# A change to a kernel

A Trainium2 kernel in raw Bass. Each change is traced through the code before it is run; then its result is given, and at the end why.

## The inputs

From the reference program:

~~~python
kernel_name = 'mk_seq_preln_d1_jaxref_r8_c5e590'
~~~

The reference program's inputs, by name, type and shape:

~~~text
L0_attn_x: float32 [8, 256, 256]
L0_attn_wq: float32 [256, 16, 128]
L0_attn_wk: float32 [256, 16, 128]
L0_attn_wv: float32 [256, 16, 128]
L0_attn_wo: float32 [16, 128, 256]
L0_ffn_gate_w: float32 [8, 256]
L0_ffn_w1: float32 [8, 256, 176]
L0_ffn_w3: float32 [8, 256, 176]
L0_ffn_w2: float32 [8, 176, 256]
L0_ffn_sw1: float32 [256, 352]
L0_ffn_sw3: float32 [256, 352]
L0_ffn_sw2: float32 [352, 256]
~~~

## The kernel

This version passes the check below. Parts that the changes do not touch are left out, as marked.

~~~python
from contextlib import ExitStack
import itertools
import numpy as np
import concourse.bass as bass
from concourse import mybir
F32 = mybir.dt.float32
F32R = mybir.dt.float32r
I32 = mybir.dt.int32
ALU = mybir.AluOpType
ACT = mybir.ActivationFunctionType
AX = mybir.AxisListType
P = 128
B, S, D = 8, 256, 256
N, H = 16, 128
DC = D // P
# ... lines 16 to 19 left out
E, I = 8, 176
SI = 2 * I
UW = 2 * I
# ... lines 23 to 48 left out
XSLOTS = 4
ESLOTS, NEAR = 12, 4
YSLOTS = 8
RP = 8
RAW = 1
# ... lines 54 to 56 left out
def build(nc, x, wq, wk, wv, wo, gate_w, w1, w3, w2, sw1, sw3, sw2, cos_t, sin_t, mask_t, ident_t,
          order_t, base_t, own_t, route_t, plan_t, zero_t, out):
    ctx = ExitStack()
    with ctx:
# ... lines 61 to 135 left out
        before, behind = (route[:, a * E * E:(a + 1) * E * E].rearrange("p (i j) -> p i j", i=E) for a in range(2))
# ... lines 137 to 168 left out
        bank = [ctx.enter_context(nc.psum_tensor(f"bank{a}", [P, 512], F32)) for a in range(8)]
# ... lines 170 to 223 left out
        qk_ps = sem("qk_ps")
        rope_mul = sem("rope_mul")
# ... lines 226 to 243 left out
        rstd2_done = sem("rstd2_done")
        xn2_done = sem("xn2_done")
# ... lines 246 to 321 left out
        def add_output(n):
            src = wo[n:n + 2].rearrange("n h d -> h n d")
            add_piece([(lambda t: t.rearrange("p (n d) -> p n d", n=2), src)],
                      [(lambda t: t.rearrange("p (n d) -> p n d", n=2), wos(0)[:, n:n + 2], wos(1)[:, n:n + 2])])
        add_pair(0, 0)
        add_values(0)
        add_pair(0, 1)
        for g in range(1, G):
            add_pair(g, 0)
            add_values(g)
            add_output((g - 1) * GH)
            add_pair(g, 1)
            add_output((g - 1) * GH + 2)
        add_output(N - GH)
        add_output(N - 2)
        def pieces_for(what, h):
            at = 3 * DC + 4 * DC * (h // GH)
            if what == "output":
                late = h // GH == G - 1
                return at + (1 if late else 5) if h % GH < 2 else at + (2 if late else 8)
            if what == "values":
                return at + 3 + h % GH
            return at + (2 if h % GH < 2 else 7)
        NATT = len(pieces)
        kept_at = []
        def add_kept(loads, width, places):
            pair = len(kept_at) % 2
            parts = [stage[:, RAW + 2 * pair + b, :].bitcast(F32R)[:, 0:width] for b in range(2)]
            add_piece(loads, [(lambda t: t[:, 0:width], parts[0], parts[1])])
            kept_at.append([(stage[0:r, RAW + 2 * pair + b, at:at + n], w_d[a, q:q + r, to:to + n])
                            for b, at, n, r, a, q, to in places])
        for u in range(2):
            for c in range(DC):
                add_kept([(lambda t: t[:, 0:UW], (sw1, sw3)[u][c * P:(c + 1) * P])], UW,
                         [(b, 0, UW, P, 0, 0, b * US + (u * DC + c) * UW) for b in range(2)])
        for n in range(0, SB, 2):
            loads, places = [], []
            for k in range(min(2, SB - n)):
                r = min(P, SI - (n + k) * P)
                loads.append((lambda t, r=r, k=k: t[0:r, k * D:(k + 1) * D], sw2[(n + k) * P:(n + k) * P + r, :]))
                places += [(b, k * D, D, r, b, 0, ends[b] + (n + k) * D) for b in range(2)]
            add_kept(loads, len(loads) * D, places)
        for e in range(E):
            for c in range(DC):
                rc = slice(c * P, (c + 1) * P)
                add_kept([(lambda t: t[:, 0:I], w1[e][rc]), (lambda t: t[:, I:UW], w3[e][rc])], UW,
                         [(b, 0, UW, P, 1, 0, e * UE + (b * DC + c) * UW) for b in range(2)])
            loads, places = [], []
            for k, r in ((0, P), (1, E_TAIL)):
                loads.append((lambda t, r=r, k=k: t[0:r, k * D:(k + 1) * D], w2[e][k * P:k * P + r, :]))
                places += [(b, k * D, D, r, 0, 0, d0 + e * DE + (2 * k + b) * D) for b in range(2)]
            places.append((0, D, D, E_TAIL, 0, 64, d0 + e * DE + 2 * D))
            add_kept(loads, 2 * D, places)
        NP = len(pieces)
        def kept_count(k):
            return sum(16 * len(kept_at[m]) for m in range(k % 2, k + 1, 2))
        def slot_of(n):
            return n % NSTAGE if n < NATT else 0
        def user_before(n):
            return max((m for m in range(n) if slot_of(m) == slot_of(n)), default=None)
        staged_count, total = [], [0] * NSTAGE
        for n, (loads, _) in enumerate(pieces):
            total[slot_of(n)] += 16 * len(loads)
            staged_count.append(total[slot_of(n)])
# ... lines 386 to 392 stand in the diff
                plan.setdefault(where, []).append(n)
            return plan
        plan = split_schedule()
        def split_now(b, h):
            return plan.get((b, h), [])
        def wait(eng, s, value):
            if not isinstance(value, int) or value > 0:
                eng.wait_ge(s, value)
        def rope_sum(eng, h):
            a = h % 2
            eng.tensor_tensor(roped[:, a], rope_cos[:, a], rope_sin[:, a], ALU.add).then_inc(rope_add, 1)
        block = ctx.enter_context(nc.Block())
        @block.sync
        def _(sp):
            x_t = x.rearrange("b (t p) d -> p (b t) d", p=P)
            sp.dma_start(resid[:, 0:ST, :], x_t[:, 0:ST, :]).then_inc(x_in, 16)
            sp.dma_start(ident[:, :], ident_t).then_inc(ident_in, 16)
            def rows_in(t):
                if t >= XSLOTS:
                    sp.wait_ge(xs_lo, t - XSLOTS + 1)
                sp.wait_ge(xt_stored, 16 * (t // ST + 1))
                src = xt_d[t // ST][:, t % ST * D:(t % ST + 1) * D].rearrange("p (c s) -> p c s", c=DC)
                sp.dma_start(xs_slot[t % XSLOTS], src).then_inc(xs_in[t % XSLOTS], 16)
            cleared_parts = []
            def clear(k, half):
                wait(sp, cleared, 16 * len(cleared_parts))
                rows, some = slice(k * S, min((k + 1) * S, REGION)), slice(half * E // 2, (half + 1) * E // 2)
                here = xs_d[0:E * REGION, :].rearrange("(e r) d -> e r d", e=E)[some, rows, :]
                zero = zero_t[0:E * S, :].rearrange("(e r) d -> e r d", e=E)[some]
                sp.dma_start(here, zero[:, 0:rows.stop - rows.start, :]).then_inc(cleared, 16)
                cleared_parts.append((k, half))
            def piece_in(n):
                m = user_before(n)
                if m is not None:
                    sp.wait_ge(w_lo[lo_by(m)], lo_count(m + 1, lo_by(m)))
                for view, src in pieces[n][0]:
                    sp.dma_start(view(stage[:, slot_of(n), :]), src).then_inc(staged[slot_of(n)], 16)
            for n in range(NATT):
                piece_in(n)
                if n == 2:
                    for dst, src in ((cosn, cos_t), (sinn, sin_t)):
                        sp.dma_start(dst[:, :], src).then_inc(tables_in, 16)
                if n == 5:
                    sp.dma_start(mask[:, :], mask_t).then_inc(mask_in, 16)
                if n == 13:
                    sp.dma_start(xt2[:, 0:2, :], order_t).then_inc(order_in, 16)
                    sp.dma_start(route[:, :], route_t).then_inc(route_in, 16)
                    sp.dma_start(base[:, :], base_t).then_inc(route_in, 16)
                    sp.dma_start(own[:, :], own_t).then_inc(own_in, 16)
                    with nc.allow_non_contiguous_dma(reason="the router's 2048 weights are transposed"):
                        for c in range(DC):
                            sp.dma_start(gate_t[:, c, :], gate_w[:, c * P:(c + 1) * P].rearrange("e p -> p e")).then_inc(
                                route_in, 16)
                if n in X_AFTER:
                    b = 1 + X_AFTER.index(n)
                    sp.dma_start(resid[:, b * ST:(b + 1) * ST, :], x_t[:, b * ST:(b + 1) * ST, :]).then_inc(
                        x1_in if b == 1 else x_rest_in, 16)
            for lo, hi, part in ((E_TAIL, 64, 2), (E_TAIL, P, 3), (64 + E_TAIL, P, 2)):
                there = w_d[0, lo:hi, d0:d0 + E * DE].rearrange("p (e m) -> p e m", e=E)[:, :, part * D:(part + 1) * D]
                sp.dma_start(there, zero_t[0:(hi - lo) * E, 0:D].rearrange("(p e) d -> p e d", e=E)).then_inc(blank, 16)
            def keep(k):
                sp.wait_ge(w_lo[1], lo_count(NATT + k + 1, 1))
                for part, there in kept_at[k]:
                    sp.dma_start(there, part).then_inc(kept[k % 2], 16)
# ... lines 457 to 471 left out
            def free(g):
                sp.wait_ge(qk_ps, LAST * N + (g + 1) * GH)
# ... lines 474 to 488 left out
            for g in range(G):
# ... lines 490 to 492 left out
                    sp.dma_start(plan_at[0][:, 0:DCONST], plan_t).then_inc(first_plan_in, 16)
                free(g)
                if g == G - 1:
                    sp.wait_ge(rope_mul, B * N)
                    rows_in(1)
                    rows_in(2)
                    rows_in(3)
                if g == 0:
                    part_in(0, 0, d0, ups_in)
                else:
                    lo = max(0, 3 * g - 3)
                    part_in(0, d0 + lo * DE, d0 + min(3 * g, E) * DE, experts_in)
                part_in(1, 2 * g * UE, (2 * g + 2) * UE, experts_in)
                if g == 0:
                    rows_in(0)
            for b in range(2):
                part_in(b, ends[b], ends[b] + (SB - 1) * D, downs_in)
                sp.dma_start(downs_s[b][0:S_TAIL, SB - 1].bitcast(F32),
                             w_d[b, 0:S_TAIL, ends[b] + (SB - 1) * D:ends[b] + SB * D]).then_inc(downs_in, 16)
            sp.wait_ge(first_plan_done, 2)
            sp.wait_ge(scattered, 64 * SEQS)
            for j in range(NEAR):
                tile_in(j)
            sp.wait_ge(max_done[1], B * N)
            sp.dma_start(plan_at[1][:, 0:DCONST], plan_t).then_inc(plan_in, 16)
            for t in range(S1, S1 + XSLOTS):
                rows_in(t)
            for j in range(NEAR, NF):
                tile_in(j)
            sp.wait_ge(cleared, CLEARED)
            sp.wait_ge(scattered, 64 * B)
            sp.wait_ge(plan_done, 2)
            for j in range(NF, NJ):
                tile_in(j)
            def result_in(t):
                src = res_d[t * TOP * P:(t + 1) * TOP * P, :].rearrange("(p c) d -> p (c d)", c=TOP)
                sp.dma_start(back[t], src).then_inc(came[t], 16)
            soon = S1 + XSLOTS + 2
            for t in range(S1 + XSLOTS, soon):
                rows_in(t)
            for n in range(YSLOTS):
                sp.wait_ge(y_out[n], 16 * len(range(n, NJ, YSLOTS)))
            for t in range(NT):
                result_in(t)
                if t % 2 == 1 and soon + t // 2 < NT:
                    rows_in(soon + t // 2)
            out_t = out.rearrange("b (s p) d -> p (b s) d", p=P)
            for t in range(NT):
                if t < BY_POOL:
                    sp.wait_ge(fin_done, t + 1)
                else:
                    sp.wait_ge(ys_add, t + 1)
                sp.dma_start(out_t[:, t:t + 1, :], resid[:, t:t + 1, :]).then_inc(stored, 16)
            sp.wait_ge(stored, 16 * NT)
        @block.tensor
        def _(pe):
            def three(out, lhs, rhs, start, stop, more=False):
                for n, (a, b) in enumerate(((1, 0), (0, 0), (0, 1))):
                    mm = pe.matmul(out, lhs[a], rhs[b], start=start and n == 0, stop=stop and n == 2,
                                   skip_group_check=more)
                return mm
            def transpose_xn(b):
                pe.wait_ge(xn_done, b + 1)
                for c in range(DC):
                    for t in range(ST):
# ... lines 558 to 565 stand in the diff
                            wait_pieces(pe, c + 1)
# ... lines 567 to 573 stand in the diff
                           [wvs(b, g)[:, c] for b in range(2)], c == 0, c == DC - 1)
                if c == DC - 1:
                    mm.then_inc(v_ps, 1)
            def scores(j):
                h, a = j % N, j % 2
                if j < WHOLE:
                    pe.wait_ge(rope_add, j + 1)
                else:
                    pe.wait_ge(qkt_lo, j + 1 - WHOLE)
                pe.matmul(p_s[a][:, 0, 0:P], roped[:, a, 0, 0:P], roped[:, a, 1, 0:P], start=True, stop=True)
                if j < WHOLE:
                    mm = pe.matmul(p_s[a][:, 1, :], roped[:, a, 0, P:2 * P], roped[:, a, 1, :], start=True, stop=True)
                else:
                    mm = three(p_s[a][:, 1, :], [qkt[a][b][:, 0, P:2 * P] for b in range(2)],
                               [qkt[a][b][:, 1, :] for b in range(2)], True, True)
                mm.then_inc(s_ps, 1)
            def transpose_probs(h):
                for k in range(3):
                    mm = pe.transpose(p_t[:, k, :], prob[h % 2][:, k * P:(k + 1) * P], ident[:, :])
                mm.then_inc(pt_ps, 1)
            def attend(h):
                g, cols = h // GH % 2, slice(h % GH * H, (h % GH + 1) * H)
                three(p_o[:, h % 2, :], [vbuf[g][b][:, cols] for b in range(2)],
                      [pts[b][:, :, :] for b in range(2)], True, False)
                pe.matmul(p_o[:, h % 2, P:2 * P], v_late[g][:, cols], pt_late[:, :], start=False,
                          stop=True).then_inc(o_ps, 1)
            def output(h):
                for t in range(ST):
                    mm = three(p_y[:, t, :], [att[h % 2][b][:, t * P:(t + 1) * P] for b in range(2)],
                               [wos(b)[:, h, :] for b in range(2)], h == 0 and t == 0,
                               h == N - 1 and t == ST - 1, more=True)
                mm.then_inc(y_ps, 1)
            def sequence(b):
                j0 = b * N
                soon = int(b is LAST)
                for h in range(12 if b is LAST else N):
                    pe.wait_ge(prob_done, j0 + h + 1)
                    transpose_probs(h)
                    if b is not LAST or h + 2 < N:
                        if b is not FIRST:
                            if h + soon == 6:
                                pe.wait_ge(xt2_cp, b)
                            if h + soon == 7:
# ... lines 617 to 629 stand in the diff
                            return
                        if h % 4 == 0:
                            pe.wait_ge(v_hi, b * 8 + 2 + h // 2)
                        if h % 4 == 2:
                            pe.wait_ge(v_lo, b * 4 + 2 + h // 4)
                        if b is FIRST and h == 0:
                            pe.wait_ge(v_lo, 1)
                        if b is FIRST and h in (0, 1, 4, 5, 8, 9):
                            wait_pieces(pe, pieces_for("values", h))
                        values(unit, h % 2)
                    half_values()
                    if h == 11 and b is not LAST:
                        pe.wait_ge(rope_mul, j0 + 15)
                        transpose_xn(b + 1)
                    if b is not FIRST and h + soon == 5:
                        pe.wait_ge(max_done[1], j0 + h + 3)
                        gate_scores(b, soon)
                    pe.wait_ge(pt_lo, j0 + h + 1)
                    if h % GH == 0:
                        pe.wait_ge(v_lo, b * 4 + h // GH + 1)
                        pe.wait_ge(v_hi, b * 8 + 2 * (h // GH) + 2)
                    attend(h)
                    if b is not FIRST and h + soon == 10:
                        pe.wait_ge(max_done[1], j0 + h + 3)
                        ranks(b, soon)
                    if h >= 1 or b is not FIRST:
                        pe.wait_ge(o_lo, j0 + h)
                        if h == 1:
                            wait(pe, resid_done, b)
                        if b is FIRST and h % 2 == 1:
                            wait_pieces(pe, pieces_for("output", h - 1))
                        output((h - 1) % N)
                    if b is not FIRST and h + soon == 4:
                        pe.wait_ge(max_done[1], j0 + h + 3)
                        turn_rows(b, soon)
            def closing():
                j0 = LAST * N
                def probs(h):
                    pe.wait_ge(prob_done, j0 + h + 1)
                    transpose_probs(h)
                def attended(h):
                    pe.wait_ge(pt_lo, j0 + h + 1)
                    attend(h)
                def finished(h):
                    pe.wait_ge(o_lo, j0 + h + 1)
                    output(h)
                probs(12)
                scores(j0 + 14)
                up_s(0, 0)
                pe.wait_ge(v_lo, B * G)
                pe.wait_ge(v_hi, B * 2 * G)
                attended(12)
                finished(11)
                probs(13)
                up_s(0, 1)
                scores(j0 + 15)
                attended(13)
                finished(12)
                probs(14)
                up_s(1, 0)
                up_s(1, 1)
                attended(14)
                finished(13)
                probs(15)
# ... lines 694 to 699 left out
            def turn_rows(n, a):
                pe.wait_ge(xn2_done, n)
                for t in range(ST):
                    for c in range(DC):
                        mm = pe.transpose(p_turn[a][:, t * DC + c, :], xn2[:, t, c * P:(c + 1) * P], ident[:, :])
                mm.then_inc(xt2_ps, 1)
            def gate_scores(n, a):
                pe.wait_ge(xt2_cp, n)
                for t in range(ST):
                    for c in range(DC):
                        mm = pe.matmul(p_gate[a][:, t, :], xt2[:, t * DC + c, :], gate_t[:, c, :], start=c == 0,
                                       stop=c == DC - 1)
                mm.then_inc(gate_ps, 1)
# ... lines 713 to 718 left out
            def up_s(t, u):
                if u == 0:
                    pe.wait_ge(xs_lo, t + 1)
                    if t == 0:
                        pe.wait_ge(rope_mul, B * N - 1)
# ... lines 724 to 734 left out
                elif t == 0:
                    pe.wait_ge(rope_mul, B * N)
# ... lines 737 to 746 left out
                for c in range(DC):
                    mm = three(p_us(t, u)[:, 0:UW], [xs_t[b][:, t % 2, c, :] for b in range(2)],
                               [ups_s[b][:, u, c, :] for b in range(2)], c == 0, c == DC - 1)
                mm.then_inc(us_ps, 1)
            def turn_s(t):
# ... lines 752 to 760 left out
                for k in range(SB):
                    r = min(P, SI - k * P)
                    mm = pe.transpose(p_as[t % 2][0:r, k, :], acts_s[:, t % 2, k * P:k * P + r], ident[:, :])
                mm.then_inc(as_ps, 1)
            def down_s(t):
# ... lines 766 to 775 left out
                for k in range(SB):
                    r = min(P, SI - k * P)
                    mm = three(p_yy[t % 2][:, 0:D], [act_s[t % 2][b][0:r, k, :] for b in range(2)],
                               [downs_s[b][0:r, k, :] for b in range(2)], k == 0, k == SB - 1)
                mm.then_inc(ys_ps, 1)
            def turn_x(j):
# ... lines 782 to 784 left out
                for c in range(DC):
                    mm = pe.transpose(p_xe[:, c, :], x_slot[j % ESLOTS][:, c * P:(c + 1) * P], ident[:, :])
                mm.then_inc(xe_ps, 1)
            def up_e(j, e):
# ... lines 789 to 795 left out
                for c in range(DC):
                    mm = three(p_ue[j % 2][:, 0:UW], [xe_t[b][:, j % 2, c, :] for b in range(2)],
                               [ups_e[b][:, bass.ds(e, 1), c, :] for b in range(2)], c == 0, c == DC - 1)
                mm.then_inc(ue_ps, 1)
            def turn_e(j):
                pe.wait_ge(acts_e_done, j + 1)
                for k in range(2):
                    mm = pe.transpose(p_as[j % 2][:, k, :], acts_e[:, j % 2, k * P:(k + 1) * P], ident[:, :])
                mm.then_inc(ae_ps, 1)
# ... lines 805 to 835 left out
            project(0, first=True)
            project(1)
# ... lines 838 to 842 left out
            for h in range(2):
                scores(h)
                pe.wait_ge(rope_mul, h + 1)
                wait_pieces(pe, 6)
                project(h + 2)
# ... lines 848 to 850 left out
            sequence(FIRST)
# ... lines 852 to 906 left out
        def _(dve):
# ... lines 908 to 912 left out
                op.then_inc(w_lo[0], 1)
            def norm_stats(b):
                for t in range(ST):
                    op = nc.vector.bn_stats(stats[:, t, :], resid[:, b * ST + t, :])
                op.then_inc(stats_done, 1)
            def norm_mv(b):
                dve.wait_ge(stats_done, b + 1)
                for t in range(ST):
                    op = nc.vector.bn_aggr(mv[:, t, :], stats[:, t, :])
                op.then_inc(mv_done, 1)
            def norm_x(b):
                dve.wait_ge(rstd_done, b + 1)
                for t in range(ST):
                    op = nc.vector.tensor_scalar(xn[:, t, :], resid[:, b * ST + t, :], mv[:, t, 0:1],
                                                 rstd[:, t:t + 1], ALU.subtract, ALU.mult)
                    if b is FIRST and t == 0:
                        op.then_inc(first_xn, 1)
                op.then_inc(xn_done, 1)
            def rope_cosines(h):
                a = h % 2
                c = cosn[:, None, :].to_broadcast([P, 2, S])
                nc.vector.tensor_tensor(rope_cos[:, a], p_qk[a][:, :, :], c, ALU.mult)
            def rope_sines(h):
                a = h % 2
                for lo, hi in ((0, 64), (64, 0)):
                    sn = sinn[lo:lo + 64, None, :].to_broadcast([64, 2, S])
                    op = nc.vector.tensor_tensor(rope_sin[lo:lo + 64, a], p_qk[a][hi:hi + 64, :, :], sn,
                                                 ALU.mult)
                op.then_inc(rope_mul, 1)
            def mask_and_max(h):
                a = h % 2
                for t, cols, keys, m in ((0, slice(0, P), slice(0, P), slice(P, 2 * P)),
                                         (1, slice(P, 3 * P), slice(0, S), slice(0, S))):
                    nc.vector.tensor_tensor_reduce(prob[a][:, cols], p_s[a][:, t, keys], mask[:, m], -SCALE, BIG,
                                                   ALU.add, ALU.min, bias[:, a, t:t + 1]).then_inc(max_done[t], 1)
            def invert(h):
                nc.vector.reciprocal(rinv[:, h % 2, :], rsum[:, h % 2, :]).then_inc(inv_done, 1)
            def value_lo(g):
                v = vbuf[g % 2]
                nc.vector.tensor_tensor(v[1][:, :], p_v[:, :], v[0][:, :], ALU.subtract).then_inc(v_lo, 1)
            def probs_lo():
                nc.vector.tensor_tensor(pts[1][:, :, :], p_t[:, 0:2, :], pts[0][:, :, :],
                                        ALU.subtract).then_inc(pt_lo, 1)
            def att_lo(h):
                a = h % 2
                nc.vector.tensor_tensor(att[a][1][:, :], p_o[:, a, :], att[a][0][:, :],
                                        ALU.subtract).then_inc(o_lo, 1)
            def xnt_low(b):
                dve.wait_ge(xnt_hi, b + 1)
                nc.vector.tensor_tensor(xnt[1][:, :, :], p_qk[0][:, :, :], xnt[0][:, :, :],
                                        ALU.subtract).then_inc(xnt_lo, 1)
            def sequence(b):
                j0 = b * N
                soon = int(b is LAST)
                for h in range(12 if b is LAST else N):
                    dve.wait_ge(pt_hi, j0 + h + 1)
                    probs_lo()
                    if b is not LAST or h + 1 < N:
                        dve.wait_ge(exp_done[1], j0 + h + 2)
                        invert((h + 1) % N)
                    if b is not LAST or h + 2 < N:
                        dve.wait_ge(s_ps, j0 + h + 3)
                        mask_and_max((h + 2) % N)
                    if b is not LAST or h + 4 < N:
# ... lines 977 to 982 stand in the diff
                    if h == 11 and b is not LAST:
                        xnt_low(b + 1)
                    if h % 4 == 1 and (b is not LAST or h < 12):
                        dve.wait_ge(v_hi, b * 8 + 3 + h // 2)
                        value_lo((h // GH + 1) % G)
                    dve.wait_ge(o_hi, j0 + h + 1)
                    att_lo(h)
                    if h == 0 and b is not FIRST:
                        residual(b - 1)
                    if b is not FIRST:
# ... lines 993 to 1008 stand in the diff
                            places(b, soon)
                        if h + soon == 11:
                            reduce_both(b)
                    if b is not LAST:
                        if h == 4:
                            if b is FIRST:
                                dve.wait_ge(x1_in, 16)
                            else:
                                dve.wait_ge(x_rest_in, 16 * (B - 2))
# ... lines 1018 to 1025 stand in the diff
            def closing():
                j0 = LAST * N
                def probs_then_inverse(h):
                    dve.wait_ge(pt_hi, j0 + h + 1)
                    probs_lo()
                    if h + 1 < N:
                        dve.wait_ge(exp_done[1], j0 + h + 2)
                        invert(h + 1)
                def biggest(h):
                    dve.wait_ge(s_ps, j0 + h + 1)
                    mask_and_max(h)
                def attended(h):
                    dve.wait_ge(o_hi, j0 + h + 1)
                    att_lo(h)
                probs_then_inverse(12)
                dve.wait_ge(rope_mul, B * N)
                dve.wait_ge(rope_add, B * N - 1)
                rope_sum(nc.vector, N - 1)
                biggest(14)
                plan_tiles(0, 0)
                attended(12)
                plan_tiles(0, 1)
                probs_then_inverse(13)
                rows_low(1)
                biggest(15)
                plan_tiles(0, 2)
                plan_tiles(0, 3)
                attended(13)
                rows_low(2)
                probs_then_inverse(14)
                plan_tiles(0, 4)
                plan_tiles(0, 5)
                plan_tiles(0, 6)
                attended(14)
                rows_low(3)
                probs_then_inverse(15)
                nc.vector.memset(acts_e[:, :, I:], 0.0)
                mult_s(0)
                attended(15)
                mult_s(1)
            def residual(b):
                dve.wait_ge(y_ps, b * N + N)
                here = resid[:, bass.ds(b * ST, ST), :]
                nc.vector.tensor_tensor(here, here, p_y[:, :, :], ALU.add).then_inc(resid_done, 1)
            def rows_stats(n, b):
                dve.wait_ge(resid_done, n)
                for t in range(ST):
                    op = nc.vector.bn_stats(stats[:, t, :], resid[:, bass.ds(b * ST + t, 1), :])
                op.then_inc(stats2_done, 1)
            def rows_mv(n):
                dve.wait_ge(stats2_done, n)
                for t in range(ST):
                    op = nc.vector.bn_aggr(mv[:, t, :], stats[:, t, :])
                op.then_inc(mv2_done, 1)
            def row_norm(b, t):
                return nc.vector.tensor_scalar(xn2[:, t:t + 1, 0:D], resid[:, bass.ds(b * ST + t, 1), :], mv[:, t, 0:1],
                                               rstd[:, t:t + 1], ALU.subtract, ALU.mult)
            def rows_norm(n, b):
                dve.wait_ge(rstd2_done, n)
                row_norm(b, 0)
                row_norm(b, 1).then_inc(xn2_done, 1)
            def compare(n):
                dve.wait_ge(logit_done, n)
                scores = pair[:, 1, :].rearrange("p (t e) -> p t e", t=ST)
                for t in range(ST):
                    op = nc.vector.tensor_tensor(above[:, t], scores[:, t, None, :].to_broadcast([P, E, E]),
                                                 scores[:, t, :, None].to_broadcast([P, E, E]), ALU.is_gt)
                op.then_inc(above_done, 1)
# ... lines 1094 to 1223 left out
            norm_x(0)
# ... lines 1225 to 1230 left out
            def rope(h):
                dve.wait_ge(qk_ps, h + 1)
# ... lines 1233 to 1239 left out
            dve.wait_ge(rope_mul, 1)
# ... lines 1241 to 1245 left out
            dve.wait_ge(qk_ps, 3)
# ... lines 1247 to 1255 left out
            sequence(FIRST)
# ... lines 1257 to 1272 left out
            for j in range(NJ):
# ... lines 1274 to 1285 left out
                if j == TURN - 1:
                    rows_norm(B, LAST)
                if j == GATE + 1:
                    compare(B)
# ... lines 1290 to 1321 left out
        def _(act):
# ... lines 1323 to 1352 left out
            def sequence(b):
                j0 = b * N
                soon = int(b is LAST)
                for h in range(12 if b is LAST else N):
# ... lines 1357 to 1376 left out
                    if b is not FIRST:
                        if h + soon == 4:
                            rows_turned(b, soon)
                        if h + soon == 5:
                            logits(b, soon)
                    for n in split_now(b, h):
                        split_hi(n)
                    if b is FIRST and h == 9:
# ... lines 1385 to 1424 left out
            def rows_high(t):
                act.wait_ge(xs_in[t % XSLOTS], 16 * (t // XSLOTS + 1))
                if t == 0:
                    act.wait_ge(qk_ps, B * N)
# ... lines 1429 to 1458 left out
            def copy_rows():
                act.wait_ge(xn2_done, B)
# ... lines 1461 to 1488 left out
            sequence(FIRST)
# ... lines 1490 to 1538 left out
        def _(pool):
            def rsqrt(ready_sem, step_sem, done_sem, count, n):
                pool.wait_ge(ready_sem, count)
                nc.gpsimd.tensor_scalar(rstd[:, 0:n], mv[:, 0:n, 1], EPS, 1.0, ALU.add, ALU.mult).then_inc(step_sem, 1)
                pool.wait_ge(step_sem, count)
                nc.gpsimd.tensor_tensor(rstd[:, 0:n], rstd[:, 0:n], mhalf[:, 0:n], ALU.pow).then_inc(done_sem, 1)
            def low(h):
                a = h % 2
                nc.gpsimd.tensor_tensor(qkt[a][1][:, :, :], roped[:, a], qkt[a][0][:, :, :],
                                        ALU.subtract).then_inc(qkt_lo, 1)
            def sequence(b):
                j0 = b * N
                soon = int(b is LAST)
                for h in range(13 if b is LAST else N):
                    if b is not LAST or h + 3 < N - 1:
                        pool.wait_ge(rope_mul, j0 + h + 4)
                        pool.wait_ge(s_ps, j0 + h + 2)
                        rope_sum(nc.gpsimd, (h + 3) % N)
                    if b is FIRST and h == 0:
                        split_lo(10)
                        split_lo(11)
                    if b is not FIRST:
                        if h + soon == 9:
                            choose(b)
                        if h + soon == 10:
                            first_place(b)
                        if h + soon == 11:
                            weigh(b)
                        if h + soon == 12:
                            address(b, b - 1)
                        if h == 15:
                            second_place(b)
                    if (b is not LAST or h + 3 < N) and j0 + h + 3 >= WHOLE:
                        pool.wait_ge(qkt_hi, j0 + h + 4 - WHOLE)
                        low((h + 3) % N)
                    if h == 6 and b is not LAST:
                        rsqrt(mv_done, vare_done, rstd_done, b + 2, ST)
                    if b is not FIRST:
                        if h == 0 and b > 1:
                            send(xn2[:, 1, :], 1, 1)
                        if h == 2:
                            wait(pool, scattered, 64 * (b - 1))
                            rsqrt(mv2_done, vare2_done, rstd2_done, b, ST)
                        if h + soon == 5:
                            store_turned(b, b - 1)
                        if h + soon == 7:
                            later_first(b)
                        if h + soon == 8:
                            sooner_first(b)
                        if h + soon == 12:
                            pool.wait_ge(own_done, 3 * b - 2)
                            pool.wait_ge(routed, b * RP - 1)
                            send(xn2[:, 0, :], 0, 0)
                        if b is LAST and h == 11:
                            send(xn2[:, 1, :], 0, 1)
                        if b is LAST and h == 12:
                            second_place(b)
                            pool.wait_ge(own_done, 3 * b - 1)
                            send(xn2[:, 0, :], 1, 0)
                            send(xn2[:, 1, :], 1, 1)
                            next_own(b)
                            pool.wait_ge(xt_stored, 16 * b)
                        if b is not LAST and h == 13:
                            send(xn2[:, 1, :], 0, 1)
                        if h == 15:
                            pool.wait_ge(own_done, 3 * b - 1)
# ... lines 1605 to 1611 stand in the diff
                    if lo_by(n) == 1:
                        split_lo(n)
            def split_lo(n):
                _, seen = pieces[n]
                pool.wait_ge(w_hi, n + 1)
                for view, hi, lo in seen:
                    op = nc.gpsimd.tensor_tensor(lo, view(stage[:, slot_of(n), :]), hi, ALU.subtract)
                op.then_inc(w_lo[1], 1)
            def store_turned(n, b):
                pool.wait_ge(xt2_cp, n)
                pool.dma_start(xt_d[bass.ds(b, 1)].rearrange("b p f -> p (b f)"),
                               xt2[:, :, :].rearrange("p k s -> p (k s)")).then_inc(xt_stored, 16)
            def later_first(n):
                pool.wait_ge(above_done, n)
                for t in range(ST):
                    op = nc.gpsimd.tensor_tensor(later[:, t], above[:, t], behind, ALU.mult)
                op.then_inc(routed, 1)
            def sooner_first(n):
                for t in range(ST):
                    op = nc.gpsimd.tensor_tensor(sooner[:, t], above[:, t].rearrange("p i j -> p j i"), before, ALU.mult)
                op.then_inc(routed, 1)
                pool.wait_ge(routed, (n - 1) * RP + 2)
                nc.gpsimd.tensor_tensor(later, later, sooner, ALU.subtract).then_inc(routed, 1)
            def choose(n):
                pool.wait_ge(pick_done, n)
                nc.gpsimd.tensor_tensor(member[:, 0:ST * E], pick[:, 0, :], pick[:, 1, :], ALU.add).then_inc(routed, 1)
                pool.wait_ge(routed, (n - 1) * RP + 4)
                nc.gpsimd.tensor_tensor(member[:, ST * E:], member[:, 0:E].bitcast(F32), member[:, E:ST * E].bitcast(F32),
                                        ALU.add).then_inc(routed, 1)
            def weigh(n):
                pool.wait_ge(place_done, 2 * n - 1)
                nc.gpsimd.tensor_tensor(prod[:, :, :, :], pick[:, None, :, :].to_broadcast([P, 2, TOP, ST * E]),
                                        pair[:, :, None, :].to_broadcast([P, 2, TOP, ST * E]), ALU.mult).then_inc(routed, 1)
            def address(n, b):
                pool.wait_ge(red_done, n)
                pool.wait_ge(cleared, 32 * n)
                nc.gpsimd.tensor_copy(slot[:, :, :], red[:, 0]).then_inc(routed, 1)
                nc.gpsimd.tensor_tensor(gaps[:, bass.ds(b * ST, ST)], red[:, 1, 0, :], red[:, 1, 1, :],
                                        ALU.subtract).then_inc(routed, 1)
            def first_place(n):
                wait(pool, own_done, 3 * (n - 1))
                nc.gpsimd.tensor_copy(xn2[:, :, D].bitcast(I32), own[:, :]).then_inc(own_done, 1)
            def second_place(n):
                pool.wait_ge(scattered, 64 * n - 32)
                nc.gpsimd.tensor_scalar(xn2[:, :, D].bitcast(I32), own[:, :], 1.0, 1.0, ALU.add,
                                        ALU.mult).then_inc(own_done, 1)
            def next_own(n):
                pool.wait_ge(own_done, 3 * n - 1)
                nc.gpsimd.tensor_scalar(own[:, :], own[:, :], float(TOP * S), 1.0, ALU.add, ALU.mult).then_inc(own_done, 1)
            def send(row, c, t):
                nc.gpsimd.indirect_dma_start(
                    out=xs_d, out_offset=bass.IndirectOffsetOnAxis(ap=slot[:, c, t:t + 1], axis=0),
                    in_=row, in_offset=None).then_inc(scattered, 16)
            def results_out(j, tiles):
                pool.wait_ge(ye_cp, tiles)
                nc.gpsimd.indirect_dma_start(
                    out=res_d, out_offset=bass.IndirectOffsetOnAxis(ap=x_slot[j % ESLOTS][:, D:RW].bitcast(I32), axis=0),
                    in_=y_slot[j % YSLOTS], in_offset=None).then_inc(y_out[j % YSLOTS], 16)
            rsqrt(mv_done, vare_done, rstd_done, 1, ST)
            split_lo(1)
            split_lo(4)
            split_lo(5)
            split_lo(6)
            pool.wait_ge(rope_mul, 2)
            pool.wait_ge(rope_add, 1)
            rope_sum(nc.gpsimd, 1)
            split_lo(7)
            pool.wait_ge(rope_mul, 3)
# ... lines 1680 to 1683 left out
            sequence(FIRST)
# ... lines 1685 to 1689 left out
            rsqrt(mv2_done, vare2_done, rstd2_done, B, ST)
# ... lines 1691 to 1762 left out
~~~

## The check

Each version is built for the chip and then run in the instruction-level simulator with its race detector on. The run must end, and the outputs must be finite and agree with the reference within bounds. A version can fail by a data race, a semaphore race, a deadlock, NaN or inf, wrong values, a read of memory that it has not written, or a refusal by the build. The simulator fills memory that was never written with NaN and refuses most reads of bytes that still belong to an earlier tile.

## Change 1, to the kernel above

~~~diff
--- before.py
+++ after.py
@@ -386,7 +386,7 @@
         FIRST, LAST = 0, B - 1
         def split_schedule():
             heads = [(FIRST, h) for h in range(10) for _ in range(2)]
-            heads += [(b, h) for b in range(1, LAST) for h in (0, 2, 4, 8, 10)]
+            heads += [(b, h) for b in range(1, LAST) for h in (0, 4, 6, 10, 12)]
             assert len(heads) == NP - EARLY
             plan = {}
             for n, where in enumerate(heads, EARLY):
@@ -558,8 +558,8 @@
                         mm = pe.transpose(p_qk[0][:, c, t * P:(t + 1) * P],
                                           xn[:, t, c * P:(c + 1) * P], ident[:, :])
                 mm.then_inc(xnt_ps, 1)
-            def project(h, first=False):
-                for m in range(2):
+            def project(h, parts=(0, 1), first=False):
+                for m in parts:
                     for c in range(DC):
                         if first and m == 0:
                             pe.wait_ge((first_lo, xnt_lo)[c], 1)
@@ -567,7 +567,8 @@
                         w = [wqk(m, b, h // GH, c, h % GH) for b in range(2)]
                         mm = three(p_qk[h % 2][:, m, :], w, [xnt[b][:, c] for b in range(2)],
                                    c == 0, c == DC - 1)
-                mm.then_inc(qk_ps, 1)
+                if parts[-1] == 1:
+                    mm.then_inc(qk_ps, 1)
             def values(unit, c, into=p_v):
                 g, t = unit // 2, unit % 2
                 mm = three(into[:, :], [xnt[b][:, c, t * P:(t + 1) * P] for b in range(2)],
@@ -617,13 +618,17 @@
                                 pe.wait_ge(logit_done, b)
                             if h + soon == 12:
                                 pe.wait_ge(place_done, 2 * b)
-                        scores(j0 + h + 2)
                     if b is not LAST or h + 4 < N:
                         if h == 12:
                             pe.wait_ge(xnt_lo, b + 2)
                         if b is FIRST and h in (0, 2, 4, 6, 8, 10):
                             wait_pieces(pe, pieces_for("heads", h))
-                        project((h + 4) % N)
+                        pe.wait_ge(rope_mul, j0 + h + 3)
+                        project((h + 4) % N, (0,))
+                    if b is not LAST or h + 2 < N:
+                        scores(j0 + h + 2)
+                    if b is not LAST or h + 4 < N:
+                        project((h + 4) % N, (1,))
                     unit = (2 + h // 2) % (2 * G)
                     def half_values():
                         if b is LAST and unit < 2:
@@ -977,6 +982,12 @@
                         dve.wait_ge(qk_ps, j0 + h + 5)
                         dve.wait_ge(rope_add, j0 + h + 3)
                         rope_cosines((h + 4) % N)
+                        if b is not FIRST and h == 3:
+                            rows_norm(b, b - 1)
+                        if b is not FIRST and h + soon == 6:
+                            compare(b)
+                        if b is not LAST and h == 9:
+                            norm_x(b + 1)
                         rope_sines((h + 4) % N)
                     if h == 11 and b is LAST:
                         rows_low(0)
@@ -993,16 +1004,6 @@
                         if h == 1:
                             rows_stats(b, b - 1)
                             rows_mv(b)
-                        if h == 2:
-                            if b is LAST:
-                                rows_norm(b, b - 1)
-                            else:
-                                dve.wait_ge(rstd2_done, b)
-                                row_norm(b - 1, 0)
-                        if h == 3 and b is not LAST:
-                            row_norm(b - 1, 1).then_inc(xn2_done, 1)
-                        if h + soon == 6:
-                            compare(b)
                         if h + soon == 8:
                             rows_rank(b)
                         if h + soon == 10:
@@ -1018,8 +1019,6 @@
                             norm_stats(b + 1)
                         if h == 5:
                             norm_mv(b + 1)
-                        if h == 9:
-                            norm_x(b + 1)
                     for n in split_now(b, h):
                         if lo_by(n) == 0:
                             split_lo(n)
@@ -1605,7 +1604,7 @@
                             send(xn2[:, 0, :], 1, 0)
                             next_own(b)
                             pool.wait_ge(xt_stored, 16 * b)
-                    for n in split_now(b, h - 1):
+                    for n in split_now(b, h - 1 if b is FIRST or h < 13 else h - 2):
                         if lo_by(n) == 1:
                             split_lo(n)
                 for n in split_now(b, N - 1):
~~~

### Trace

1. Hunks in order.
- `split_schedule`: heads for b=1..6 move from (0,2,4,8,10) to (0,4,6,10,12). This touches `stage`, `w_hi`, `w_lo[1]`, `kept`.
- `project`: gains `parts`; `qk_ps` rises only when `parts[-1] == 1`.
- PE `sequence`: half m=0 of `project(h+4)` comes before `scores(h+2)` and half m=1 after it, with a new wait on `rope_mul`. This touches banks `p_qk` and `p_s`.
- DVE `sequence`: `rows_norm`, `compare` and `norm_x` move between `rope_cosines` and `rope_sines`. This touches `xn2`, `above`, `xn`.
- The old places of those three are removed.
- Pool: split index is h-1, or h-2 from h=13 for b past FIRST.

2. Head count: five heads per b before and after, so `assert len(heads) == NP - EARLY` holds. Pieces remain numbered in rising (b,h) order.

3. Does Pool execute every piece once? For b=1..6, h=0..12 gives indices -1..11, h=13 gives 11 again, h=14 gives 12, h=15 gives 13, and the tail gives 15. Index 11 is used twice and 14 never, but the plan has no entry at either. The pieces run at Pool h=1, 5, 7, 11, 14. For FIRST the index remains h-1 and the heads are 0..9. LAST has none. Each runs exactly once, in order.

4. Pool against ACT: `split_lo` waits `w_hi, n + 1`, raised by `split_hi` in ACT iterations 0, 4, 6, 10, 12. Each is before its Pool turn at 1, 5, 7, 11, 14. The ACT piece at 12 needs its staged load, which `piece_in` issues after the previous piece's `w_lo`, from Pool h=11. Pool h=11 does not need ACT h=12.

5. Clears: `address` waits `pool.wait_ge(cleared, 32 * n)` at h=12 for b=1..6. Formerly all five pieces of b were split before it; now only four are. If SP placed the second clear of that b behind the keep of its fifth piece, Pool would stop at `address` while SP waited on Pool h=14. The SP order of `clear` and `keep` is in left-out lines 457 to 488. The question stays open as a deadlock risk, with no printed line deciding it.

6. Calls of `project`: `project(0, first=True)` is by keyword; `project(1)` and `project(h + 2)` use both parts and increment once. In `sequence`, `(0,)` gives no increment and `(1,)` gives one, so one head still raises `qk_ps` by one. `mm` is defined in both cases.

7. Accumulation: `three(p_qk[h % 2][:, m, :], ...)` starts each half with its own start flag. Half m=0 is complete when half m=1 clears the bank's bits; the Trainium skill's PSUM page says bits are cleared, not data. The scores between them go to `p_s`, filled under separate handles. The finished m=0 data survives.

8. Does half m=0 overwrite something unread? At iteration h the bank is `p_qk[h % 2]`, and the last head to use it is h+2.
- FIRST h=0: the wait is `rope_mul` >= 3, meaning head 2's sines are done.
- h=7: the wait is j0+10, head 9, the last user of bank 1.
- h=13: the wait is j0+16, head 15, bank 1.
- h=14: the wait is j0+17, head 0 of the next b, DVE h=12.
Cosines precede sines on the DVE, whose queue is FIFO, and the increment rides on the last sine operation. The formerly implied order through `rope_add` is thus replaced by a direct one.

9. `p_qk[0]` also holds the transposed xn. At h=11 `transpose_xn(b+1)` waits `rope_mul, j0 + 15`, head 14. At h=12 the project waits `xnt_lo, b + 2`, raised after `xnt_hi`, so ACT and DVE have both read the bank. That wait still stands first.

10. Does delaying `scores(14)` behind the `xnt_lo` wait close a cycle? DVE reaches `xnt_low` at h=11 needing `s_ps` j0+14 (scores 13), `qk_ps` j0+16 (project 15) and `rope_add` j0+14. All come from PE h=11 or earlier and Pool h=10. `xnt_hi` needs the transpose issued at PE h=11. `mask_and_max(14)` is DVE h=12, behind `xnt_low` in the old code too, so ACT could not have relied on it. No cycle shows.

11. Waits on the shared `p_s` banks: `xt2_cp` at h+soon=6, `logit_done` at 7, `place_done` at 12 remain in the first `if`, still before `scores`. Old code had them before the project as well.

12. `rows_norm` at DVE h=3 waits `rstd2_done, b`. Pool produces it at h=2, after `rope_mul` j0+6 (DVE h=1), `s_ps` j0+4 (PE h=1) and `scattered` 64*(b-1). None needs DVE h=3's sines. The scatter wait also closes the overwrite of `xn2` rows still being sent. For b before LAST, `rstd` is next rewritten at Pool h=6 after `mv_done`, from DVE h=5, behind this read.

13. `turn_rows` waits `xn2_done`: for LAST it is at PE h=3, after project 7 is complete. DVE h=3 needs `qk_ps` j0+8, already issued, so the wait resolves. Middle b turns at h=4.

14. `compare` at DVE h=6 (LAST: h=5) waits `logit_done`, from ACT one iteration earlier, fed by `gate_scores` at PE h=5 (h=4). That needs `max_done[1]` j0+8 (j0+7), which DVE gives in iteration 5 (4). The sines of head 10 (9) are not needed by any of these printed lines. `above` is consumed by Pool at h+soon=7 under `above_done`.

15. `norm_x(b+1)` at h=9 waits `rstd_done`, Pool h=6, fed by `norm_mv` at DVE h=5. Its overwrite of `xn` follows the previous transpose, since DVE already passed `xnt_hi` in the preceding sequence or prelude. PE reads at h=11 under `xn_done`. All three moved calls fall where h+4<N or b is not LAST, so none is lost.

16. Removed block waits: `rstd2_done` is inside `rows_norm`; its single `xn2_done` increment is on the second row, as before. Operand forms are unchanged, so engine legality is unaltered.

17. The riskiest visible access is the early half write into `p_qk`, closed by `pe.wait_ge(rope_mul, j0 + h + 3)`. The clear order of step 5 is the remaining risk, a hang if it exists. No printed line gives a fault, so a pass is the expected result.

Verdict before the run: it passes the check (chance of passing: 77 in 100).

### Result

The version passed the check.

## Why change 1 passed

A near version failed with a data race:

~~~text
PsumBankConflict: PSUM bank conflict (core 0): PE WRITE(bank0) and the earlier DVE READ(bank0) both use PSUM bank 0, partitions 0-31, and nothing orders them: the earlier instruction is DVE instruction #28 and engine PE is only synchronized with DVE instructions through #26.
Prior Instruction I-9330 : DVE TensorTensor out=[dt.float32@work_set+181248:[[2816, 64], [1, 512]]] in=[dt.float32@bank0_set:[[512, 64], [1, 512]], dt.float32@sinn_set+16384:[[256, 64], [0, 2], [1, 256]]] op=AluOpType.mult  update:S[rope_mul]++1
[cut]
~~~

From that version to this one:

~~~diff
--- before.py
+++ after.py
@@ -624,4 +624,5 @@
                         if b is FIRST and h in (0, 2, 4, 6, 8, 10):
                             wait_pieces(pe, pieces_for("heads", h))
+                        pe.wait_ge(rope_mul, j0 + h + 3)
                         project((h + 4) % N, (0,))
                     if b is not LAST or h + 2 < N:
~~~

The weak place is the early half, `project((h + 4) % N, (0,))`, which now overwrites `p_qk[h % 2]` before `scores(j0 + h + 2)`. In the earlier kernel the scores came first. Their waits on `rope_add`, or on `qkt_lo` from `WHOLE` onward, came after Pool or DVE had consumed `rope_mul`, so they carried the order from the old bank's DVE readers. Moving scores behind half m=0 removes that protection. At FIRST h=0 nothing printed replaces it. From h=2 on, and in later sequences, the `pt_lo` wait of PE's previous iteration also comes after head h+2's sines in the DVE queue.

`pe.wait_ge(rope_mul, j0 + h + 3)` restores it. The last head to use the bank is h+2, and its last sine multiply raises `rope_mul` to j0+h+3. At FIRST h=0 that is 3, while the prelude's printed waits reach only 2.

The near version lacks exactly this line. Its message names a PE write to bank 0 against DVE #28, a multiply reading bank 0 that updates `rope_mul`, with PE synchronized only through #26. The pair is likely project(4) against head 2's sines, since the message gives no head number.

The deciding rule comes from the message, and the PSUM page agrees: two engines on the same bank and quadrant need an order between them.

On a chip. No chip run of this version is shown, and a pass in the simulator leaves that open.

The trace in hindsight. The forecast was right. Step 8 decided it: it matched head h+2's last reader to the new wait for h=0, 7, 13 and 14. Step 8's "through `rope_add`" is incomplete: from `WHOLE` onward `scores` waits on `qkt_lo`. Step 5 rested on left-out `clear` and `keep` calls; the pass settles that the simulated run does not hang there. Step 10's absence of a cycle is likewise confirmed, though the ACT lines that raise `xnt_hi` are left out. Step 14's ACT timing for `logits` is printed.

To carry over. When a PSUM write moves ahead of another operation on its engine, list the waits that operation supplied indirectly, and check that some wait, direct or indirect, still covers the bank's last reader.
